# A change to a kernel

A Trainium2 kernel in raw Bass. Each change is traced through the code before it is run; then its result is given, and at the end why.

## The inputs

The reference program's inputs, by name, type and shape:

~~~text
L0_attn_x: float32 [16, 512, 128]
L0_attn_Wq: float32 [128, 128]
L0_attn_bq: float32 [128]
L0_attn_Wk: float32 [128, 128]
L0_attn_bk: float32 [128]
L0_attn_Wv: float32 [128, 128]
L0_attn_bv: float32 [128]
L0_attn_Wo: float32 [128, 128]
L0_attn_bo: float32 [128]
L0_ffn_gate_w: float32 [8, 128]
L0_ffn_w1: float32 [8, 512, 128]
L0_ffn_w2: float32 [8, 128, 512]
L0_ffn_w3: float32 [8, 512, 128]
~~~

## The kernel

This version passes the check below. Parts that the changes do not touch are left out, as marked.

~~~python
from contextlib import ExitStack
import numpy as np
import concourse.bass as bass
from concourse import mybir
P = 128
NB, L, D = 16, 512, 128
NH = 16
DK = D // NH
NT = NB * L
QC = L // P
HG = 4
NG = NH // HG
VW = 32
PARTS = 3
KR = PARTS * PARTS * DK
MR = 2
E, F = 8, 512
FC = F // P
HALVES = 2
TK = HALVES * P
REGION = NT + TK
FULL = 2 * NT // TK - (E - 1)
TILES = FULL + (2 * NT - FULL * TK) // P + E - 1
ROUTED = NB - 3
FIRST = 2 * ROUTED * L // TK - (E - 1)
ROW = 132
# ... lines 27 to 32 left out
def layer(nc, xT, x, wqT, wkT, wvT, woT, bq, bk, bv, bo, gateT, w1T, w3T, w2T, out):
# ... lines 34 to 37 left out
    rows_d = nc.dram_tensor("rows_d", [E * REGION + E * TK, ROW], f32).ap()
# ... lines 39 to 42 left out
    with ctx:
        def sb(name, shape, dt=f32):
            return ctx.enter_context(nc.sbuf_tensor(name + "_sb", shape, dt))
        def sem(name):
            return ctx.enter_context(nc.semaphore(name))
        regions = [sb(f"region{n}", [P, E * F]) for n in range(4)]
        QS = [regions[n][:, :].bitcast(bf16).rearrange("p (h q) -> p h q", h=NH) for n in (0, 1)]
        KS = [regions[n][:, :].bitcast(bf16).rearrange("p (h q) -> p h q", h=NH) for n in (2, 3)]
# ... lines 51 to 69 left out
        VE = [sb(f"values{n}", [P, QC, NH, VW]) for n in range(2)]
# ... lines 71 to 75 left out
        TN = sb("TN", [P, NG, L // VW, VW])
        recips = sb("recips", [P, 2, NG * QC * HG])
        T1, T2 = (sb(n, [P, NG, L // VW, DK]) for n in ("T1", "T2"))
        attn = sb("attn", [P, L // VW, NG, DK])
# ... lines 80 to 89 left out
        mags = sb("magnitudes", [P, QC, E])
        rank = sb("rank", [P, QC])
        H = sb("H", [P, 2, QC, E])
        Hs = sb("Hs", [P, QC, E])
        place = sb("place", [P, QC, E])
        dist = sb("dist", [P, 2, QC, E])
        absl = sb("absl", [P, QC, E])
        factor = sb("factor", [P, 2, QC, E])
        kept = sb("kept", [P, 2, QC, E])
        expd = sb("expd", [P, 2, QC, E])
        wsum = sb("wsum", [P, 2, QC])
        prefix = sb("prefix", [P, 2, QC, E])
        offs = sb("offs", [P, QC + 1, E])
        pos = [sb(f"pos{n}", [P, 2, QC], i32) for n in range(2)]
# ... lines 104 to 109 stand in the diff
        f_stats = sb("final_stats", [P, 2, QC, 6])
        partition = sb("partition", [P, 1])
        tab = sb("tab", [1, 5, TILES])
        tabc = sb("tabc", [1, 7, E])
        padded = sb("padded", [1, 2, 2 * E])
        tabi, end_i = sb("tabi", [1, E], i32), sb("end_i", [1, E], i32)
        row0_i = sb("row0_i", [1, TILES], i32)
        woff_i = sb("woff_i", [1, TILES], i32)
        def psum(name, banks):
            return ctx.enter_context(nc.psum_tensor(name, [P, banks, L], f32))
        mx_ps = [psum(f"mx_ps{n}", 2) for n in range(2)]
        ring_ps = [psum(f"ring_ps{n}", 1) for n in range(3)]
        acc_ps = psum("acc_ps", 1)
        def carve(n, at, words):
            return pt_flat[n][:, at:at + words]
        RING, YRING = 6, 3
        values_flat = VE[0][:, :, :, :].rearrange("p c h v -> p (c h v)")
        XG = [values_flat[:, n * HALVES * ROW:(n + 1) * HALVES * ROW].rearrange("p (w r) -> p w r", w=HALVES)
# ... lines 128 to 133 stand in the diff
        HH = [carve(0, at + n * FC * TK, FC * TK).rearrange("p (c q) -> p c q", c=FC) for n in range(2)]
        at += 2 * FC * TK
# ... lines 136 to 142 stand in the diff
        FRING, RRING = 6, 4
        def carve3(n):
            return carve(1, n * L, L).rearrange("p (c d) -> p c d", c=QC)
        Y0, Y1 = ([carve3(FRING * k + n) for n in range(FRING)] for k in range(2))
        RES = [carve3(2 * FRING + n) for n in range(RRING)]
        sum_ps = [mx_ps[n // 2][:, n % 2, :] for n in range(4)]
        s_weights_qk, s_weights_qk_last = sem("weights_qk"), 16 * 2
        s_biases_qk = sem("biases_qk")
        s_weights, s_weights_last = sem("weights"), 16 * 8
        s_const, s_woh = sem("constants"), sem("halved_wo")
        s_pre, s_logits, s_mags = sem("gate_sum_step"), sem("logits_done"), sem("magnitudes_done")
        s_ones, s_const_dve = sem("rows_of_ones"), sem("constants_dve")
        s_pool_const, s_warm = sem("pool_constant"), sem("functions_loaded")
        s_xT, s_x = [sem(f"xT_loaded{n}") for n in range(2)], sem("x_loaded")
        s_split, s_split_step = sem("qk_split"), sem("qk_split_step")
        s_k0_split, s_k0_step = sem("first_k_split"), sem("first_k_split_step")
        s_parts_stored = [sem(f"{n}_parts_stored") for n in "qk"]
        s_qk_loaded, UNIT_LOADS = [sem(f"qk_loaded{n}") for n in range(2 * NG)], 16 * 2 * PARTS
        s_v_step = sem("values_without_key0")
        s_mx_ready, s_mx_done = sem("mx_ready"), sem("mx_done")
        s_m_split, s_m_split_step = sem("m_split"), sem("m_split_step")
        s_m_loaded = [sem(f"m_loaded{n}") for n in range(2)]
        s_ring_ready, s_ring_done = sem("ring_ready"), sem("ring_done")
        s_pv_ready, s_acc_drained = sem("pv_ready"), sem("acc_drained")
        s_norm, s_at = sem("norm_step"), sem("attn_transposed")
        s_xb, s_ysum = sem("x_plus_bo"), sem("residual_sum")
        s_ln, s_rstd = sem("ln_step"), sem("rstd_done")
        s_rt, s_expd, s_offs = sem("route_step"), sem("expd_done"), sem("offsets_step")
        s_sent_step, s_scattered = sem("sent_x"), sem("scattered")
        s_tab, s_tab_done = sem("table_step"), sem("table_done")
# ... lines 173 to 179 stand in the diff
        s_y_out = [sem(f"y_scattered{n}") for n in range(YRING)]
        s_f_in = [sem(f"final_loaded{n}") for n in range(FRING)]
        s_f_step, s_f_rstd, s_f_sum = sem("final_step"), sem("final_rstd"), sem("final_sum")
        s_f_norm = sem("final_norm")
        s_f_stored = [sem(f"final_stored{n}") for n in range(RRING)]
        s_f_vareps = sem("final_vareps")
        UNITS, STEPS = NB * NG, 2 * QC
        PERIODS = range(-3 * NG, NB * NG)
        def is_unit(u):
            return 0 <= u < UNITS
        def is_seq(b):
            return 0 <= b < NB
        BEHIND = {(0, 5): ("px", -2), (1, 3): ("v0", 1), (1, 5): ("v1", 1), (2, 3): ("wo0", -1), (2, 5): ("wo1", -1),
                  (3, 1): ("q", 3), (3, 5): ("k", 3)}
# ... lines 194 to 213 left out
        TAIL_RING = {(1, 1): ("px", NB - 2), (4, 0): ("wo0", NB - 1), (4, 1): ("wo1", NB - 1),
                     (15, 1): ("px", NB - 1)}
        TAIL = ring_count
        for what in TAIL_RING.values():
            ring_at[what] = ring_count
            ring_count += 1
        def bank_of(n):
            return ring_ps[n % 3 if n < TAIL else 2][:, 0, :]
        def qk_loaded(u):
            return s_qk_loaded[u % (2 * NG)], UNIT_LOADS * (u // (2 * NG) + 1)
        def split_no(b, which):
            return 2 * b + which - (b > 0)
        def split_done(b, which):
            return (s_k0_split, 1) if (b, which) == (0, 1) else (s_split, split_no(b, which) + 1)
        def halves(t):
# ... lines 229 to 234 stand in the diff
            return 0 <= t < TILES
        SPARE, SENT = 16, 16 * 2 * QC
        NORM, LN, RT, SENT_STEPS, OFFS = 6, 2 * QC, 20, QC + 3, QC + 1
        block = ctx.enter_context(nc.Block())
        @block.sync
        def _(sp):
            def load_xT(b):
                if is_seq(b - 2):
                    sp.wait_ge(s_ring_ready, ring_at["v1", b - 2] + 1)
                sp.dma_start(xT_sb[b % 2][:, :], xT[:, b * L:(b + 1) * L]).then_inc(s_xT[b % 2], 16)
            load_xT(0)
            for dst, src in ((wq_sb, wqT), (wk_sb, wkT)):
                sp.dma_start(dst[:, :], src).then_inc(s_weights_qk, 16)
            for dst, src in ((wvg_sb[:, 0:D], wvT), (gate_sb[:, :], gateT)):
                sp.dma_start(dst, src).then_inc(s_weights, 16)
            for j in range(HG):
                sp.dma_start(wo_sb[VW * j:VW * (j + 1), :],
# ... lines 252 to 258 left out
            def store_parts(b, which):
# ... lines 260 to 263 left out
                sp.dma_start(parts_d[b % 2, which].rearrange("t d (h q) -> (d h) t q", q=L),
                             qk_parts[which][:, :, :]).then_inc(s_parts_stored[which], 16)
            def load_qk(u):
                b, g = divmod(u, NG)
                if g == 0:
                    sp.wait_ge(s_parts_stored[0], 16 * (b + 1))
                    sp.wait_ge(s_parts_stored[1], 16 * (b + 1))
# ... lines 271 to 277 left out
                for a in range(PARTS):
# ... lines 279 to 282 left out
                    sp.dma_start(KS[b % 2][rows, HG * g:HG * (g + 1), :],
# ... lines 284 to 296 left out
            for p in PERIODS:
# ... lines 298 to 304 left out
                if g == 2:
                    if is_seq(b + 2):
                        store_parts(b + 2, 1)
                    if 2 < b + 3 < NB:
                        load_xT(b + 3)
                if (b, g) in ((-2, 2), (-1, 0)):
                    load_xT(b + 3)
                if is_unit(p + 6):
                    load_qk(p + 6)
                if UNITS - 2 * NG < p <= UNITS - NG:
                    load_weights(p - 1, s_w13, (W1, w1T), (W3, w3T))
                elif p > UNITS - NG:
                    load_weights(p - 1, s_w2, (W2, w2T))
            def pad_end(e):
                sp.wait_ge(s_ends, 1)
                end = sp.value_load(end_i[0:1, e:e + 1], min_val=0, max_val=E * REGION - TK)
                sp.dma_start(rows_d[bass.ds(end, P), :], padrow[:, :]).then_inc(s_pad, 16)
            load_x(NB - 1)
# ... lines 323 to 330 stand in the diff
                elif t == FIRST:
# ... lines 332 to 342 stand in the diff
            def final_load(b):
                if b >= FRING:
                    sp.wait_ge(s_f_sum, b - FRING + 1)
                for s, rows in enumerate((Y0, Y1)):
                    sp.dma_start(rows[b % FRING], y_f[s, b]).then_inc(s_f_in[b % FRING], 16)
            def final_store(b):
                sp.wait_ge(s_f_norm, b + 1)
                sp.dma_start(out_f[b], RES[b % RRING]).then_inc(s_f_stored[b % RRING], 16)
            for b in range(FRING):
                final_load(b)
            for b in range(NB + 3):
                if b + FRING < NB:
                    final_load(b + FRING)
                if b >= 3:
                    final_store(b - 3)
            for b in range(NB - RRING, NB):
                sp.wait_ge(s_f_stored[b % RRING], 16 * (b // RRING + 1))
        @block.tensor
        def _(pe):
# ... lines 362 to 366 left out
            def maxima(u, k):
# ... lines 368 to 374 left out
                for i in range(2):
                    c = 2 * (k % 2) + i
                    last = nc.tensor.matmul(mx_ps[n % 2][:, i, :], QS[b % 2][0:KR, h, P * c:P * (c + 1)],
                                            KS[b % 2][0:KR, h, :], start=True, stop=True)
                last.then_inc(s_mx_ready, 1)
            def scores(u, i):
# ... lines 381 to 385 left out
                nc.tensor.matmul(bank, KS[b % 2][0:KR + MR, h, P * c:P * (c + 1)],
                                 QS[b % 2][0:KR + MR, h, :], start=True, stop=True).then_inc(s_ring_ready, 1)
            def values(u, c):
                b, g = divmod(u, NG)
                if c == 0:
                    if u > 0:
                        pe.wait_ge(s_acc_drained, u)
                    pe.wait_ge(s_ring_done, ring_at["st", u, 15] + 1)
                    pe.wait_ge(s_v_step, 3 * (b + 1))
                for j in range(HG):
                    last = nc.tensor.matmul(acc_ps[VW * j:VW * (j + 1), 0, :], VE[b % 2][:, c, HG * g + j, :],
                                            PT[u % 2][:, j, c, :], start=(c == 0), stop=(c == QC - 1))
                if c == QC - 1:
                    last.then_inc(s_pv_ready, 1)
# ... lines 400 to 404 left out
            def behind(name, b):
                bank = ring_bank(name, b)
                if name == "q":
                    pe.wait_ge(s_xT[b % 2], 16 * (b // 2 + 1))
                    last = nc.tensor.matmul(bank, wq_sb[:, :], xT_sb[b % 2][:, :], start=True, stop=True)
                elif name == "k":
                    last = nc.tensor.matmul(bank, wk_sb[:, :], xT_sb[b % 2][:, :], start=True, stop=True)
                elif name == "gc":
# ... lines 413 to 417 left out
                    last = nc.tensor.transpose(bank[:, 2 * P:3 * P], bo_sb[:, :], ident[:, :])
                elif name == "gw":
                    pe.wait_ge(s_ring_done, ring_at["gc", b] + 1)
                    for n in range(2):
                        last = nc.tensor.matmul(bank[:, E * n:E * (n + 1)], ysum[:, n, :], wvg_sb[:, D:D + E],
                                                start=True, stop=True)
                elif name in ("v0", "v1"):
                    for i in range(QC // 2):
                        c = QC // 2 * int(name[1:]) + i
                        last = nc.tensor.matmul(bank[:, (D + E) * i:(D + E) * (i + 1)], xT_sb[b % 2][:, P * c:P * (c + 1)],
                                                wvg_sb[:, :], start=True, stop=True)
                elif name in ("wo0", "wo1"):
# ... lines 430 to 432 left out
                    for i in range(QC // 2):
                        c = QC // 2 * int(name[2:]) + i
                        last = nc.tensor.matmul(bank[:, (D + E) * i:(D + E) * (i + 1)], attnT[:, P * c:P * (c + 1)],
                                                wog_sb[:, :], start=True, stop=True)
                elif name == "px":
                    pe.wait_ge(s_rt, RT * b + 12)
                    nc.tensor.matmul(bank[:, 0:QC * E], upper[:, :], Hs[:, :, :], start=True, stop=True)
                    last = nc.tensor.matmul(bank[:, QC * E:2 * QC * E], ones[:, :], Hs[:, :, :],
                                            start=True, stop=True)
                last.then_inc(s_ring_ready, 1)
            pe.wait_ge(s_weights_qk, s_weights_qk_last)
            for p in PERIODS:
                b, g = divmod(p, NG)
                for k in range(STEPS):
# ... lines 447 to 449 left out
                        maxima(p + 2, k)
                    if p + 2 in (0, 1):
                        for n in range(2):
                            nc.tensor.matmul(acc_ps[:, 0, :], QS[0][0:KR, HG * (p + 2), 0:P],
                                             KS[0][0:KR, HG * (p + 2), :], start=True, stop=True)
                    if is_unit(p):
                        scores(p, 2 * k + 1)
                    if is_unit(p - 1) and k % 2 == 1:
                        values(p - 1, k // 2)
                    if k == 1 and is_unit(p + 1):
                        negmax_to_rows(p + 1)
                    if (p, k) in ONCE:
                        behind(*ONCE[p, k])
                    if (g, k) in BEHIND:
# ... lines 464 to 477 stand in the diff
                for c in range(FC):
                    n = P * halves(t)
                    last = nc.tensor.matmul(up_ps[:, c, 0:n], W1T[t % 2][:, P * c:P * (c + 1)], XGT[t % 2][:, 0:n],
                                            start=True, stop=True)
                last.then_inc(s_up, 1)
            def tile_lin(t):
                pe.wait_ge(s_w_copied, 2 * t + 2)
                if t >= 1:
                    pe.wait_ge(s_h, t)
                for c in range(FC):
                    n = P * halves(t)
                    last = nc.tensor.matmul(lin_ps[:, c, 0:n], W3T[t % 2][:, P * c:P * (c + 1)], XGT[t % 2][:, 0:n],
                                            start=True, stop=True)
                last.then_inc(s_lin, 1)
            def tile_down(t):
                if t == FIRST:
                    pe.wait_ge(s_tab_done, 3)
                expert = pe.value_load(woff_i[0:1, t:t + 1], min_val=0, max_val=(E - 1) * F)
# ... lines 496 to 507 stand in the diff
                if t == 0:
                    for c in (0, 1) if place == 0 else (2, 3):
                        values(UNITS - 1, c)
                if (t, place) in TAIL_RING:
                    behind(*TAIL_RING[t, place])
# ... lines 513 to 532 stand in the diff
                    pe.wait_ge(s_f_norm, b - 3)
                for n, part in enumerate((Y0, Y1)):
                    last = nc.tensor.matmul(sum_ps[b % 4], ident[:, :], part[b % FRING].rearrange("p c d -> p (c d)"),
                                            start=(n == 0), stop=(n == 1))
                last.then_inc(s_f_sum, 1)
        @block.scalar
        def _(act):
            for dst, src in ((bq_sb, bq), (bk_sb, bk)):
                nc.scalar.dma_start(dst[:, :], src).then_inc(s_biases_qk, 16)
            act.wait_ge(s_pool_const, 1)
            nc.scalar.activation(warm[:, :], ones[:, 0:1], ACT.Identity).then_inc(s_warm, 1)
            act.wait_ge(s_biases_qk, 16 * 2)
            def ring_bank(*what):
                act.wait_ge(s_ring_ready, ring_at[what] + 1)
# ... lines 547 to 596 left out
            def load_first_queries(u):
                act.wait_ge(s_parts_stored[0], 16)
# ... lines 599 to 628 left out
                            behind(name, b + off)
                            if (name, b + off) == ("v1", 0):
                                for u in (2, 3):
                                    load_first_queries(u)
                    if (g, k) == (3, 6) and is_seq(b - 1):
                        magnitudes(b - 1)
                    if (g, k) == (0, 4) and is_seq(b - 2):
                        routing_exp(b - 2)
            def copy_weights(t):
                if t >= 2:
                    act.wait_ge(s_lin, t - 1)
                if t == FIRST:
                    act.wait_ge(s_tab_done, 3)
                expert = act.value_load(woff_i[0:1, t:t + 1], min_val=0, max_val=(E - 1) * F)
# ... lines 643 to 650 stand in the diff
            act.wait_ge(s_tab_done, 1)
# ... lines 652 to 659 stand in the diff
                act.wait_ge(s_up, t + 1)
                if t == 0:
# ... lines 662 to 669 stand in the diff
                    routing_exp(NB - 2 if t == 1 else NB - 1)
                for place in range(2):
                    if (t, place) in TAIL_RING:
                        behind(*TAIL_RING[t, place])
            for b in range(NB):
                act.wait_ge(s_f_rstd, 3 * (b + 1))
                if b >= RRING:
                    act.wait_ge(s_f_stored[b % RRING], 16 * (b // RRING))
                for c in range(QC):
                    last = nc.scalar.activation(RES[b % RRING][:, c, :], sum_ps[b % 4][:, P * c:P * (c + 1)], ACT.Identity,
                                                scale=f_rstd[:, b % 2, c:c + 1], bias=f_shift[:, b % 2, c:c + 1])
                last.then_inc(s_f_norm, 1)
        @block.vector
        def _(dve):
# ... lines 684 to 691 left out
            def clear(n):
# ... lines 693 to 695 left out
                cst(V.tensor_scalar(VE[n][:, 0, :, 2 * DK + 1], VE[n][:, 0, :, 2 * DK + 1], notkey0[:, 0:1],
                                    None, ALU.mult))
# ... lines 698 to 718 left out
            def sums_by_query(u):
# ... lines 720 to 723 left out
                V.transpose(TN[:, g, :, :].rearrange("p c v -> p (c v)"), acc_ps[:, 0, :]).then_inc(s_acc_drained, 1)
# ... lines 725 to 727 left out
            def reciprocals(b):
                dve.wait_ge(s_acc_drained, NG * (b + 1))
                V.scalar_tensor_tensor(out=r2, in0=z, scalar=1e-9, in1=z2, op0=ALU.mult, op1=ALU.max)\
# ... lines 731 to 755 left out
            def route(rb, part):
# ... lines 757 to 759 left out
                def best(s, step):
                    V.tensor_reduce(top[:, s, :], LL[:, s, :, :], axis=AXX, op=ALU.max).then_inc(s_rt, 1)
                    rt(step + 1)
                    V.scalar_tensor_tensor(out=dist[:, s, :, :], in0=LL[:, s, :, :], scalar=-1.0,
                                           in1=per_chunk(top[:, s, :]), op0=ALU.mult, op1=ALU.add).then_inc(s_rt, 1)
                def first_of_best(s, step):
                    rt(step)
                    V.scalar_tensor_tensor(out=absl[:, :, :], in0=dist[:, s, :, :], scalar=0.0, in1=rev[:, :, :],
                                           op0=ALU.is_equal, op1=ALU.mult).then_inc(s_rt, 1)
# ... lines 769 to 774 left out
                elif part == 1:
# ... lines 776 to 778 left out
                    V.scalar_tensor_tensor(out=L2, in0=H1, scalar=-BIG, in1=L1,
                                           op0=ALU.mult, op1=ALU.add).then_inc(s_rt, 1)
                    rt(6)
                    best(1, 6)
                elif part == 2:
# ... lines 784 to 787 left out
                    V.tensor_tensor(Hs[:, :, :], H1, H2, ALU.add).then_inc(s_rt, 1)
                elif part == 3:
# ... lines 790 to 793 left out
                    V.scalar_tensor_tensor(out=kept[:, :, :, :], in0=factor[:, :, :, :], scalar=JITTER2,
                                           in1=dist[:, :, :, :], op0=ALU.mult, op1=ALU.is_ge).then_inc(s_rt, 1)
                elif part == 4:
                    rt(14)
                    dve.wait_ge(s_expd, rb + 1)
                    V.tensor_tensor(factor[:, :, :, :], kept[:, :, :, :], expd[:, :, :, :], ALU.mult)\
                     .then_inc(s_rt, 1)
                    rt(15)
                    V.tensor_reduce(wsum[:, :, :], factor[:, :, :, :], axis=AXX, op=ALU.add).then_inc(s_rt, 1)
# ... lines 803 to 807 left out
                else:
                    dve.wait_ge(s_offs, OFFS * (rb + 1))
                    V.tensor_tensor(place[:, :, :], prefix[:, 0, :, :], offs[:, 0:QC, :], ALU.add).then_inc(s_rt, 1)
                    rt(18)
                    V.tensor_tensor(factor[:, :, :, :], H[:, :, :, :], per_choice(place[:, :, :]), ALU.mult)\
# ... lines 813 to 826 left out
            def running_sum():
                of, into = padded[:, 0, :], padded[:, 1, :]
                tb(V.tensor_copy(of[:, E:2 * E], tiles))
                for shift in (1, 2):
                    tb(V.tensor_tensor(into[:, E:2 * E], of[:, E:2 * E], of[:, E - shift:2 * E - shift], ALU.add))
                    of, into = into, of
                tb(V.tensor_tensor(cum, of[:, E:2 * E], of[:, E - 4:2 * E - 4], ALU.add))
            def tile_places(first, last):
                ge, gn = tile_by_expert(first, last)
                which = slice(first, last)
                no = tab[:, 4, 0:last - first]
                def by_tile(x):
                    return x.unsqueeze(1).to_broadcast([1, last - first, E])
                tb(V.tensor_scalar(move, tiles, -1.0, None, ALU.mult))
                tb(V.tensor_tensor(move, move, start, ALU.subtract))
                tb(V.tensor_tensor(move[:, 0:E - 1], move[:, 0:E - 1], start[:, 1:E], ALU.add))
                tb(V.tensor_tensor(ge, tile_no[:, 0:last - first].unsqueeze(2).to_broadcast([1, last - first, E]),
                                   by_tile(cum), ALU.is_ge))
                tb(V.tensor_reduce(expert[:, which], ge, axis=AXX, op=ALU.add))
                tb(V.tensor_tensor(gn, ge, by_tile(move), ALU.mult))
                tb(V.tensor_reduce(no, gn, axis=AXX, op=ALU.add))
            def tile_rows(first, last, rows):
                which = slice(first, last)
                no = tab[:, 4, 0:last - first]
                tb(V.tensor_tensor(no, tile_no[:, 0:last - first], no, ALU.add))
                tb(V.tensor_tensor(no, no, start[:, 0:1].to_broadcast([1, last - first]), ALU.add))
                tb(V.tensor_scalar(row0[:, which], expert[:, which], float(REGION), None, ALU.mult))
                tb(V.scalar_tensor_tensor(out=row0[:, which], in0=no, scalar=float(rows), in1=row0[:, which],
                                          op0=ALU.mult, op1=ALU.add))
                tb(V.tensor_copy(row0_i[:, which], row0[:, which]))
                tb(V.tensor_scalar(woff[:, which], expert[:, which], float(E - 1), float(F), ALU.min, ALU.mult))
                V.tensor_copy(woff_i[:, which], woff[:, which]).then_inc(s_tab_done, 1)
            def take(n):
# ... lines 860 to 862 left out
                tb(V.tensor_tensor(taken, taken, upto, ALU.add))
            def first_tables():
                dve.wait_ge(s_parts_stored[0], 16 * NB)
# ... lines 866 to 870 left out
                whole_tiles(cnt, TK)
                running_sum()
                tile_places(0, FIRST)
                tile_rows(0, FIRST, TK)
                take(FIRST)
            def full_by_expert():
                tb(V.tensor_tensor(cnt, offs[0:1, QC, :], eoff[0:1, :], ALU.subtract))
                whole_tiles(cnt, TK)
# ... lines 879 to 881 left out
            def rest_by_expert():
                tb(V.tensor_scalar_add(cnt, cnt, float(P - 1)))
                whole_tiles(cnt, P)
                tb(V.tensor_scalar(start, taken, float(HALVES), None, ALU.mult))
                tb(V.tensor_tensor(tiles, tiles, start, ALU.subtract))
                running_sum()
            for p in PERIODS:
                b, g = divmod(p, NG)
                for k in range(STEPS):
# ... lines 891 to 906 left out
                    if (p, k) == (UNITS - 2, 2):
                        first_tables()
            def tail(t):
                if t == 0:
                    sums_by_query(UNITS - 2)
                    route(NB - 2, 0)
                    route(NB - 2, 1)
                elif t == 1:
                    sums_by_query(UNITS - 1)
                    reciprocals(NB - 1)
                    route(NB - 2, 2)
                    route(NB - 2, 3)
                elif t == 2:
                    route(NB - 2, 4)
                elif t == 3:
                    attn_to_rows(NB - 1)
                elif t == 4:
                    route(NB - 2, 5)
                elif t == 6:
                    ln_stats(NB - 1)
                    ln_moments(NB - 1)
                elif t in (12, 13):
                    route(NB - 1, 2 * (t - 12))
                    route(NB - 1, 2 * (t - 12) + 1)
                elif t == 15:
                    route(NB - 1, 4)
                elif t == 19:
                    route(NB - 1, 5)
                elif t == 20:
                    V.tensor_copy(end_i[:, :], offs[0:1, QC, :]).then_inc(s_ends, 1)
                elif t == 22:
                    full_by_expert()
                elif t == 24:
                    tile_places(FIRST, FULL)
                elif t == 26:
                    tile_rows(FIRST, FULL, TK)
                elif t == 28:
                    take(FULL - FIRST)
                elif t == 30:
                    rest_by_expert()
                elif t == 32:
# ... lines 948 to 972 stand in the diff
                    dve.wait_ge(s_f_step, 2 * QC * (b - 1))
                for c in range(QC):
                    V.bn_stats(f_stats[:, b % 2, c, :], sum_ps[b % 4][:, P * c:P * (c + 1)]).then_inc(s_f_step, 1)
                if b >= 2:
                    dve.wait_ge(s_f_rstd, 3 * (b - 1))
                for c in range(QC):
                    dve.wait_ge(s_f_step, 2 * QC * b + c + 1)
                    V.bn_aggr(f_meanvar[:, b % 2, c, :], f_stats[:, b % 2, c, :]).then_inc(s_f_step, 1)
                dve.wait_ge(s_f_step, 2 * QC * (b + 1))
                V.tensor_scalar(f_vareps[:, b % 2, :], f_meanvar[:, b % 2, :, 1], EPS, None, ALU.add)\
                 .then_inc(s_f_vareps, 1)
        @block.gpsimd
        def _(pool):
            G = nc.gpsimd
# ... lines 987 to 996 left out
            cst(G.tensor_scalar(centre[:, :], ident[:, :], -1.0 / D, 2.0, ALU.add, ALU.mult))
# ... lines 998 to 1000 left out
            cst(G.iota(eoff[:, :], pattern=[[REGION // 64, E]], base=0, channel_multiplier=0,
                       allow_small_or_imprecise_dtypes=True))
            cst(G.tensor_scalar(eoff[:, :], eoff[:, :], 64.0, None, ALU.mult))
# ... lines 1004 to 1008 left out
            cst(G.iota(tab[:, 0, :], pattern=[[1, TILES]], base=0, channel_multiplier=0,
# ... lines 1010 to 1021 left out
            def split_qk(b, which):
# ... lines 1023 to 1025 left out
                if b > 0:
                    pool.wait_ge(s_parts_stored[which], 16 * b)
# ... lines 1028 to 1034 left out
            def values_without_key0(b):
# ... lines 1036 to 1039 left out
                G.tensor_tensor(VEb[:, :, :, 0:DK], VEb[:, :, :, DK:2 * DK],
                                bv_sb[:, :].rearrange("p (h d) -> p h d", h=NH).unsqueeze(1)
                                           .to_broadcast([P, QC, NH, DK]), ALU.add).then_inc(s_v_step, 1)
                pool.wait_ge(s_v_step, 3 * b + 1)
                G.tensor_scalar(VEb[:, 0, :, DK:2 * DK], VEb[:, 0, :, 0:DK], notkey0[:, 0:1], None,
                                ALU.mult).then_inc(s_v_step, 1)
                G.tensor_copy(VEb[:, 1:QC, :, DK:2 * DK], VEb[:, 1:QC, :, 0:DK]).then_inc(s_v_step, 1)
            def normalise(b):
# ... lines 1048 to 1050 left out
                def per_head(n):
                    return recips[:, n, :].unsqueeze(2).to_broadcast([P, NG * L // VW, DK])
                pool.wait_ge(s_norm, NORM * b + 3)
                G.tensor_tensor(by_head(T1), SUMS[:, :, 0:DK], per_head(0), ALU.mult).then_inc(s_norm, 1)
                G.tensor_tensor(by_head(T2), SUMS[:, :, DK:2 * DK], per_head(1), ALU.mult).then_inc(s_norm, 1)
# ... lines 1056 to 1058 left out
                G.tensor_tensor(attn[:, :, :, :].rearrange("p c g d -> p g c d"), T1[:, :, :, :], T2[:, :, :, :],
                                ALU.add).then_inc(s_norm, 1)
            def add_bo(b):
# ... lines 1062 to 1064 left out
                G.tensor_tensor(x_sb[:, :, :], x_sb[:, :, :],
                                bo_sb[:, :].unsqueeze(1).to_broadcast([P, QC, D]), ALU.add).then_inc(s_xb, 1)
            def residual(b):
# ... lines 1068 to 1070 left out
                G.tensor_tensor(pregate[:, :, :], attn_out[:, :, D:D + E], xgate[b % 3][:, :, :], ALU.add)\
# ... lines 1072 to 1075 left out
                G.tensor_tensor(ysum[:, :, :], attn_out[:, :, 0:D], x_sb[:, :, :], ALU.add).then_inc(s_ysum, 1)
            def inverse_deviation(b):
                pool.wait_ge(s_ln, LN * (b + 1))
                G.tensor_scalar(rstd[:, :], meanvar[:, :, 1], EPS, 4.0, ALU.add, ALU.mult).then_inc(s_rstd, 1)
                pool.wait_ge(s_rstd, 2 * b + 1)
                pool.wait_ge(s_pre, 2 * b + 1)
                G.tensor_tensor(pregate[:, :, :], pregate[:, :, :],
                                bog_sb[:, :].unsqueeze(1).to_broadcast([P, QC, E]), ALU.add).then_inc(s_pre, 1)
# ... lines 1084 to 1089 left out
                G.tensor_tensor(LL[:, 0, :, :], pregate[:, :, :],
                                rstd[:, :].unsqueeze(2).to_broadcast([P, QC, E]), ALU.mult).then_inc(s_logits, 1)
            def send_x(b):
# ... lines 1093 to 1096 left out
                for c in range(QC):
                    G.tensor_scalar(first[:, c, :], ysum[:, c, :], meanvar[:, c, 0:1], rstd[:, c:c + 1],
                                    ALU.subtract, ALU.mult).then_inc(s_sent_step, 1)
# ... lines 1100 to 1104 left out
                G.tensor_scalar(dest[:, :, :], dest[:, :, :], float(L), None, ALU.add).then_inc(s_sent_step, 1)
            def count_rows(b):
# ... lines 1107 to 1114 left out
                for c in range(QC):
                    pool.wait_ge(s_offs, OFFS * b + 1 + c)
                    G.tensor_tensor(offs[:, c + 1, :], offs[:, c, :], prefix[:, 1, c, :], ALU.add).then_inc(s_offs, 1)
            def scatter(b, s, chunks=range(QC)):
                pool.wait_ge(s_rt, RT * (b + 1))
                pool.wait_ge(s_sent_step, SENT_STEPS * (b + 1))
                for c in chunks:
                    G.indirect_dma_start(rows_d, bass.IndirectOffsetOnAxis(ap=pos[b % 2][:, s, c:c + 1], axis=0),
                                         XE[b % 2][:, c, s, :], None).then_inc(s_scattered, 16)
            r = E * REGION
            G.dma_start(rows_d[r:r + E * TK, :].rearrange("(e p) w -> p e w", p=P),
                        padrow[:, :].unsqueeze(1).to_broadcast([P, E * HALVES, ROW])).then_inc(s_scattered, 16)
            for p in PERIODS:
# ... lines 1128 to 1155 left out
                if g == 3:
                    if is_seq(b - 1):
                        send_x(b - 1)
                    if b == NB - 1:
# ... lines 1160 to 1163 left out
            def tail(t):
                b = NB - 1
                if t == 0:
                    add_bo(b)
                elif t == 1:
                    normalise(b)
                elif t == 2:
                    count_rows(b - 1)
                elif t == 5:
                    residual(b)
                elif t == 7:
                    inverse_deviation(b)
                elif t == 17:
                    send_x(b)
                elif t == 18:
                    count_rows(b)
                elif 20 <= t < 20 + 2 * QC:
                    scatter(b, *chunk(t - 20))
                if 6 <= t < 6 + 2 * QC:
                    scatter(b - 1, *chunk(t - 6))
            for t in range(TILES):
                tail(t)
                pool.wait_ge(s_y, t + 1)
                for w in range(halves(t)):
                    G.indirect_dma_start(y_d, bass.IndirectOffsetOnAxis(
                        ap=XG[t % RING][:, w, D:D + 1].bitcast(i32), axis=0), YO[t % YRING][:, w, :], None,
                        bounds_check=2 * NT - 1, oob_is_err=False).then_inc(s_y_out[t % YRING], 16)
            for b in range(NB):
# ... lines 1192 to 1195 left out
                G.tensor_scalar(f_negmean[:, n, :], f_meanvar[:, n, :, 0], -1.0, None, ALU.mult).then_inc(s_f_rstd, 1)
# ... lines 1197 to 1199 left out
                G.tensor_tensor(f_shift[:, n, :], f_negmean[:, n, :], f_rstd[:, n, :], ALU.mult).then_inc(s_f_rstd, 1)
# ... lines 1201 to 1205 left out
def kernel(**inputs):
# ... lines 1207 to 1229 left out
    return r.results[0]["out"].reshape(NB, L, D)
~~~

## The check

Each version is built for the chip and then run in the instruction-level simulator with its race detector on. The run must end, and the outputs must be finite and agree with the reference within bounds. A version can fail by a data race, a semaphore race, a deadlock, NaN or inf, wrong values, a read of memory that it has not written, or a refusal by the build. The simulator fills memory that was never written with NaN and refuses most reads of bytes that still belong to an earlier tile.

## Change 1, to the kernel above

~~~diff
--- before.py
+++ after.py
@@ -104,6 +104,7 @@
         dest = sb("dest", [P, 2, QC])
         XE = [sb(f"sent{n}", [P, QC, 2, ROW]) for n in range(2)]
         padrow = sb("padrow", [P, ROW])
+        row_blocks = sb("row_blocks", [P, 2 * TK])
         f_meanvar = sb("final_meanvar", [P, 2, QC, 2])
         f_vareps, f_negmean, f_rstd, f_shift = (sb(f"final_{n}", [P, 2, QC])
                                                 for n in ("vareps", "negmean", "rstd", "shift"))
@@ -128,6 +129,9 @@
               for n in range(RING)]
         parts_flat = [t[:, :, :].rearrange("p t q -> p (t q)").bitcast(f32) for t in qk_parts]
         XGT = [parts_flat[1][:, n * TK:(n + 1) * TK] for n in range(2)]
+        XB = [row_blocks[:, 0:TK], row_blocks[:, TK:2 * TK],
+              values_flat[:, RING * HALVES * ROW:RING * HALVES * ROW + TK], parts_flat[1][:, 2 * TK:3 * TK]]
+        BRING = len(XB)
         at = 0
         SG = [carve(0, at + n * FC * TK, FC * TK).rearrange("p (c q) -> p c q", c=FC) for n in range(2)]
         at += 2 * FC * TK
@@ -136,7 +140,7 @@
         YO = [carve(0, at + n * TK, TK).rearrange("p (w d) -> p w d", w=HALVES) for n in range(YRING)]
         W1T, W3T = ([t[:, :] for t in ts] for ts in (xT_sb, full))
         up_ps, lin_ps = (mx_ps[n][:, :, :].rearrange("p k (c q) -> p (k c) q", q=TK) for n in range(2))
-        xgt_ps, y_ps = ring_ps[0][:, 0, :], ring_ps[1][:, 0, :]
+        xgt_ps, y_ps = ring_ps[0][:, 0, :], [ring_ps[1][:, 0, :], acc_ps[:, 0, :]]
         def tile_by_expert(first, last):
             words = (last - first) * E
             return [parts_flat[0][0:1, n * words:(n + 1) * words].rearrange("p (t e) -> p t e", e=E) for n in range(2)]
@@ -173,7 +177,8 @@
         s_ends, s_pad = sem("expert_ends"), sem("padding_stored")
         s_w13, s_w2 = sem("expert_weights_in"), sem("expert_weights_out")
         s_xg = [sem(f"xg_loaded{n}") for n in range(RING)]
-        s_xgt_ready, s_xgt = sem("xgt_ready"), sem("xgt_drained")
+        s_xb_in = [sem(f"row_blocks_loaded{n}") for n in range(BRING)]
+        s_turned, s_xgt_ready, s_xgt = sem("rows_turned"), sem("xgt_ready"), sem("xgt_drained")
         s_up, s_lin, s_silu, s_h = sem("up_ready"), sem("lin_ready"), sem("silu_done"), sem("h_done")
         s_w_copied = sem("tile_weights_copied")
         s_y_ready, s_y = sem("y_ready"), sem("y_drained")
@@ -229,6 +234,8 @@
             return HALVES if t < FULL else 1
         def rows_in(t):
             return s_xg[t % RING], 16 * (t // RING + 1)
+        def blocks_in(t):
+            return s_xb_in[t % BRING], 16 * (P // VW) * (t // BRING + 1)
         def rows_out(t):
             return s_y_out[t % YRING], 16 * sum(halves(n) for n in range(t % YRING, t + 1, YRING))
         def is_tile(t):
@@ -323,8 +330,26 @@
             sp.wait_ge(s_scattered, SPARE + SENT * ROUTED)
             sp.wait_ge(s_tab_done, 1)
             sp.wait_ge(s_pv_ready, UNITS - NG)
+            def first_row(t):
+                return sp.value_load(row0_i[0:1, t:t + 1], min_val=0, max_val=E * REGION + (E - 1) * TK)
+            def load_blocks(t):
+                if t >= BRING:
+                    sp.wait_ge(s_turned, t - BRING + 1)
+                elif t == BRING - 1:
+                    sp.wait_ge(s_parts_stored[1], 16 * NB)
+                row = first_row(t)
+                for i in range(P // VW):
+                    sp.dma_start(XB[t % BRING][VW * i:VW * (i + 1), :].rearrange("s (j r) -> s j r", r=VW),
+                                 rows_d[bass.ds(row, TK), VW * i:VW * (i + 1)].rearrange("(j s) r -> s j r", s=VW))\
+                      .then_inc(s_xb_in[t % BRING], 16)
+            def load_rows(t):
+                if t >= RING:
+                    sp.wait_ge(*rows_out(t - RING))
+                row = first_row(t)
+                sp.dma_start(XG[t % RING][:, 0:halves(t), :], rows_d[bass.ds(row, P * halves(t)), :]
+                             .rearrange("(w p) r -> p w r", p=P)).then_inc(s_xg[t % RING], 16)
             for t in range(TILES):
-                if t == RING:
+                if t == BRING:
                     load_weights(UNITS - 1, s_w2, (W2, w2T))
                 elif RING + 21 <= t < RING + 21 + E:
                     pad_end(t - RING - 21)
@@ -332,11 +357,11 @@
                     sp.wait_ge(s_scattered, SPARE + SENT * NB)
                     sp.wait_ge(s_pad, 16 * E)
                     sp.wait_ge(s_tab_done, 3)
-                if t >= RING:
-                    sp.wait_ge(*rows_out(t - RING))
-                row = sp.value_load(row0_i[0:1, t:t + 1], min_val=0, max_val=E * REGION + (E - 1) * TK)
-                sp.dma_start(XG[t % RING][:, 0:halves(t), :], rows_d[bass.ds(row, P * halves(t)), :]
-                             .rearrange("(w p) r -> p w r", p=P)).then_inc(s_xg[t % RING], 16)
+                if t < FULL:
+                    load_blocks(t)
+                for n in range(t - 2 if t <= FULL else t, t - 1 if t < FULL else t + 1):
+                    if is_tile(n):
+                        load_rows(n)
             for t in range(TILES - YRING, TILES):
                 sp.wait_ge(*rows_out(t))
             sp.wait_ge(s_pv_ready, UNITS)
@@ -464,14 +489,17 @@
                         name, off = BEHIND[g, k]
                         if is_seq(b + off):
                             behind(name, b + off)
-            def tile_in(t):
+            def small_tile_in(t):
                 pe.wait_ge(*rows_in(t))
                 for w in range(halves(t)):
                     last = nc.tensor.transpose(xgt_ps[:, TK * (t % 2) + P * w:TK * (t % 2) + P * (w + 1)],
                                                XG[t % RING][:, w, 0:P], ident[:, :])
                 last.then_inc(s_xgt_ready, 1)
             def tile_up(t):
-                pe.wait_ge(s_xgt, t + 1)
+                if t < FULL:
+                    pe.wait_ge(s_turned, t + 1)
+                else:
+                    pe.wait_ge(s_xgt, t - FULL + 1)
                 pe.wait_ge(s_w_copied, 2 * t + 1)
                 if t >= 1:
                     pe.wait_ge(s_silu, t)
@@ -496,12 +524,13 @@
                 if t == 0:
                     pe.wait_ge(s_w2, 16 * NG)
                 pe.wait_ge(s_h, t + 1)
+                if t == 1:
+                    pe.wait_ge(s_acc_drained, UNITS)
                 if t >= 2:
                     pe.wait_ge(s_y, t - 1)
                 for w in range(halves(t)):
-                    at = TK * (t % 2) + D * w
                     for c in range(FC):
-                        last = nc.tensor.matmul(y_ps[:, at:at + D], HH[t % 2][:, c, P * w:P * (w + 1)],
+                        last = nc.tensor.matmul(y_ps[t % 2][:, D * w:D * (w + 1)], HH[t % 2][:, c, P * w:P * (w + 1)],
                                                 W2[:, bass.ds(expert + c * D, D)], start=(c == 0), stop=(c == FC - 1))
                 last.then_inc(s_y_ready, 1)
             def beside(t, place):
@@ -513,20 +542,19 @@
             pe.wait_ge(s_tab_done, 1)
             pe.wait_ge(s_ring_done, TAIL)
             pe.wait_ge(s_mx_done, STEPS * UNITS)
-            tile_in(0)
             for t in range(TILES + 1):
                 if is_tile(t):
                     tile_up(t)
                 beside(t, 0)
-                if is_tile(t + 1):
-                    tile_in(t + 1)
+                if FULL <= t + 1 < TILES:
+                    small_tile_in(t + 1)
+                if is_tile(t):
+                    tile_lin(t)
                 if is_tile(t - 1):
                     tile_down(t - 1)
-                if is_tile(t):
-                    tile_lin(t)
                 beside(t, 1)
             for n in range(IDLE):
-                nc.tensor.matmul(acc_ps[:, 0, :], KS[1][:, 0, 0:P], KS[1][:, 0, :], start=True, stop=True)
+                nc.tensor.matmul(ring_ps[2][:, 0, :], KS[1][:, 0, 0:P], KS[1][:, 0, :], start=True, stop=True)
             for b in range(NB):
                 pe.wait_ge(s_f_in[b % FRING], 16 * 2 * (b // FRING + 1))
                 if b >= 4:
@@ -643,8 +671,8 @@
                 for to, held in ((W1T, W1), (W3T, W3)):
                     nc.scalar.activation(to[t % 2], held[:, bass.ds(expert, F)], ACT.Copy, scale=2.0)\
                       .then_inc(s_w_copied, 1)
-            def tile_in(t):
-                act.wait_ge(s_xgt_ready, t + 1)
+            def small_tile_in(t):
+                act.wait_ge(s_xgt_ready, t - FULL + 1)
                 n = P * halves(t)
                 nc.scalar.activation(XGT[t % 2][:, 0:n], xgt_ps[:, TK * (t % 2):TK * (t % 2) + n], ACT.Copy)\
                   .then_inc(s_xgt, 1)
@@ -652,8 +680,6 @@
             act.wait_ge(s_w13, 16 * 2 * NG)
             act.wait_ge(*split_done(NB - 1, 1))
             copy_weights(0)
-            act.wait_ge(s_parts_stored[1], 16 * NB)
-            tile_in(0)
             for t in range(TILES):
                 if is_tile(t + 1):
                     copy_weights(t + 1)
@@ -662,8 +688,8 @@
                     act.wait_ge(s_pv_ready, UNITS - 1)
                 n = P * halves(t)
                 nc.scalar.activation(SG[t % 2][:, :, 0:n], up_ps[:, :, 0:n], ACT.Silu).then_inc(s_silu, 1)
-                if is_tile(t + 1):
-                    tile_in(t + 1)
+                if FULL <= t + 1 < TILES:
+                    small_tile_in(t + 1)
                 if t == 10:
                     magnitudes(NB - 1)
                 if t in (1, 13):
@@ -948,25 +974,38 @@
                     tile_places(FULL, TILES)
                 elif t == 34:
                     tile_rows(FULL, TILES, P)
+            def turn_rows(t):
+                dve.wait_ge(*blocks_in(t))
+                if t == 0:
+                    dve.wait_ge(s_parts_stored[1], 16 * NB)
+                if t >= 2:
+                    dve.wait_ge(s_lin, t - 1)
+                V.transpose(XGT[t % 2][:, :], XB[t % BRING]).then_inc(s_turned, 1)
+            turn_rows(0)
             for t in range(TILES + 1):
-                tail(t)
-                if is_tile(t - 1):
-                    dve.wait_ge(s_y_ready, t)
-                    if t - 1 >= YRING:
-                        dve.wait_ge(*rows_out(t - 1 - YRING))
-                    for w in range(halves(t - 1)):
-                        at = TK * ((t - 1) % 2) + D * w
-                        row = XG[(t - 1) % RING][:, w, :]
-                        last = V.scalar_tensor_tensor(out=YO[(t - 1) % YRING][:, w, :], in0=y_ps[:, at:at + D],
-                                                      scalar=row[:, D + 1:D + 2], in1=row[:, 0:D],
-                                                      op0=ALU.mult, op1=ALU.add)
-                    last.then_inc(s_y, 1)
+                if t == 0:
+                    tail(t)
+                if t + 1 < FULL:
+                    turn_rows(t + 1)
+                if t > 0:
+                    tail(t)
                 if is_tile(t):
                     dve.wait_ge(s_silu, t + 1)
                     dve.wait_ge(s_lin, t + 1)
                     n = P * halves(t)
                     V.tensor_tensor(HH[t % 2][:, :, 0:n], lin_ps[:, :, 0:n], SG[t % 2][:, :, 0:n], ALU.mult)\
                      .then_inc(s_h, 1)
+                if is_tile(t - 1):
+                    dve.wait_ge(*rows_in(t - 1))
+                    dve.wait_ge(s_y_ready, t)
+                    if t - 1 >= YRING:
+                        dve.wait_ge(*rows_out(t - 1 - YRING))
+                    for w in range(halves(t - 1)):
+                        row = XG[(t - 1) % RING][:, w, :]
+                        last = V.scalar_tensor_tensor(out=YO[(t - 1) % YRING][:, w, :], in0=y_ps[(t - 1) % 2][:, D * w:D * (w + 1)],
+                                                      scalar=row[:, D + 1:D + 2], in1=row[:, 0:D],
+                                                      op0=ALU.mult, op1=ALU.add)
+                    last.then_inc(s_y, 1)
             for b in range(NB):
                 dve.wait_ge(s_f_sum, b + 1)
                 if b >= 2:
~~~

### Trace

1. Hunks in order.
- `row_blocks`: 512 new fp32 words per partition.
- `XB`: four buffers (two in `row_blocks`, one in `VE[0]` at words 1584 to 1840, one in `parts_flat[1]` at 512 to 768), with `BRING` = 4.
- `y_ps`: a list of two banks, `ring_ps[1]` and `acc_ps`.
- New semaphores `s_xb_in` (four) and `s_turned`, and the helper `blocks_in`.
- SP: `load_blocks` and a delayed `load_rows`; the last W2 piece moves to t=4.
- PE: `tile_in` becomes `small_tile_in` for t>=57; `tile_up` waits on `s_turned`; `tile_down` takes a new bank and an `s_acc_drained` wait; `tile_lin` goes before `tile_down`; the idle matmuls go to `ring_ps[2]`.
- ACT: the `s_parts_stored[1]` wait and `tile_in(0)` go; counts shift by FULL.
- DVE: `turn_rows`; H(t) now precedes y(t-1); a `rows_in` wait is added.

2. Numbers. FULL = 64-7 = 57, FIRST = 52-7 = 45, TILES = 57+14+7 = 78, UNITS = 64, RING = 6.

3. Does the block transpose yield the right XGT? The DMA puts `rows_d[row+32j+s, 32i+r]` at partition 32i+s, column 32j+r. The Trainium skill says the Vector transpose works in independent 32×32 blocks, so out[32i+r, 32j+s] holds row 32j+s, feature 32i+r. That is the full transpose of a 256-row tile, and columns stop at 128, below ROW. Input and output start at partition 0 in SBUF and both are fp32. The values match.

4. Extents. `VE[0]` has 4·16·32 = 2048 words and XB[2] ends at 1840. A parts buffer is 128 partitions by 3·512 bf16 = 768 words (the store rearranges `(d h) t q`), and XB[3] ends at 768, after XGT's 512. The largest row is E*REGION+7*TK, and 256 more ends exactly at the tensor's end. The SBUF total cannot be formed because declarations are left out; growth is 2 KiB.

5. Who owned these bytes before? `VE[0]` last served sequence 14, units 56 to 59; SP's `sp.wait_ge(s_pv_ready, UNITS - NG)` (60) precedes every load. XB[3] is guarded by `elif t == BRING - 1: sp.wait_ge(s_parts_stored[1], 16 * NB)`. XGT's first write is now on DVE, with its own wait on that semaphore at t=0. ACT loses its wait, but its first XGT write is for tile 57, long after.

6. XB reuse. Each load raises its semaphore by 4·16 = 64, and `blocks_in` asks 64·(t//4+1): t=0 64, t=4 128, t=56 960. Load 4 waits `s_turned` >= 1, so turn 0 has already consumed its count. Two generations never share the semaphore in flight, the hazard the Trainium skill describes for DMA counts.

7. SP row loads. t=0 and 1 give negative n or nothing valid; t=2 loads 0; t=56 loads 54; t=57 gives range(55, 58); t=58 gives 58; t=77 gives 77. Each tile is loaded once, so the `rows_in` counts hold. At t=45 the FIRST waits come before blocks 45, and rows 43 simply follow them.

8. Can SP wait on work that needs SP? DVE's y(0), at t=1, needs blocks 2 and rows 0, both issued by SP t=2 with no tile wait. Down(0) needs W2, loaded at SP t=4; before it only XB[3]'s store wait stands. Load 4 needs turn 0; load 6 needs turn 2, which needs lin(0), not down. At t=8 rows 6 wait for out(0). At t=57 rows 57 wait for out(51), which needs PE trip 52, before any small tile. Rows 61 wait for out(55), whose PE trip 56 needs only rows 57. At t=45 SP waits for table 3, from DVE `tail(34)`, while blocks up to 44 are in. `pad_end` at 27 needs `tail(20)`. `load_weights`' inner wait is left out.

9. Does placing `turn_rows(0)` before `tail(0)` block? It needs SP past `s_pv_ready` 60, table 1 and 13 scattered sequences, all made in the main loop. The inner wait of `load_x(NB - 1)` is left out. PE's values(63) needs `s_acc_drained` 63 from `tail(0)`, and up(0) needs turn 0 only. Turn 2 needs lin(0), which follows values c=0,1 and hence `tail(0)`; then `tail(1)` gets `s_pv_ready` 64 after beside(0,1). The order goes forward.

10. PE and DVE swap. PE trip t: up(t), lin(t), down(t-1). DVE: H(t), then y(t-1). lin(t) waits `s_h` >= t, which is H(t-1) from the previous DVE trip; down(t-1) waits the same count; H(t) needs lin(t), issued before down(t-1). No cycle. At t=78 only down(77) and y(77) remain.

11. Does H(t) overwrite HH[t%2] before down(t-2) reads it? H(t) no longer follows y(t-1). However y(t-2), one DVE trip earlier, waited `dve.wait_ge(s_y_ready, t)` with that trip's t, namely t-1, so down(t-2) is complete. SG[t%2] is safe too: up(t) follows lin(t-1), which waited for H(t-2).

12. Banks for y. Down(t) can now run beside y(t-1). The Trainium skill calls one bank and quadrant shared by PE write and DVE read a collision; even and odd tiles now use different banks. Down(t) waits `s_y` >= t-1, so y(t-2) has left the bank. For t=1 `acc_ps` must be free of unit 63: `pe.wait_ge(s_acc_drained, UNITS)`, met in DVE `tail(1)`, and PE reaches down(1) in trip 2. `ring_ps[1]` is free through `pe.wait_ge(s_ring_done, TAIL)`. The two halves w run as complete groups in turn, so clearing bits harms no open group.

13. Idle matmuls in `ring_ps[2]`: its last tail user is px of sequence 15 at t=15. Its drain feeds the counts behind table 3, which PE awaits at FIRST. `acc_ps` would hold y(77); this bank does not.

14. XGT. turn(t) waits `s_lin` >= t-1, so lin(t-2) has read the buffer. For tile 57 ACT writes XGT[1] after `copy_weights(57)`, which waits `s_lin` >= 56, so lin(55) is done. `s_xgt` and `s_xgt_ready` start at 1 for tile 57 on both sides. From tile 58 on, PE's transposes for t+1 follow up(t)'s `s_xgt` wait, so ACT has left `ring_ps[0]`; for tile 57 the bank is free through `pe.wait_ge(s_ring_done, TAIL)`.

15. Removed PE wait on `rows_in` for full tiles. DVE reads XG's residual and weight columns; the new `dve.wait_ge(*rows_in(t - 1))` covers that, and Pool's index read follows `s_y`. XG reuse waits `rows_out`.

16. Pool's tail needs `s_y` t before `tail(t)`, met at the end of DVE trip t; DVE's consumers (`tail(3)` of Pool 1, `tail(4)` of 2, `tail(6)` of 5, `tail(12)` of 7, `tail(19)` of 18) sit at least one trip later. No new loop arises.

17. Weighing: every moved ordering has a closing wait. The riskiest access is HH's overwrite by H(t) ahead of y(t-1), closed by y(t-2)'s `s_y_ready` wait. What remains open is the left-out SBUF total and the left-out waits inside `load_x` and `load_weights`. The forecast is a pass.

Verdict before the run: it passes the check (chance of passing: 86 in 100).

### Result

The version passed the check.

## Why change 1 passed

A near version failed with a data race:

~~~text
PsumBankConflict: PSUM bank conflict (core 0): PE WRITE(ring_ps1) and the earlier DVE READ(ring_ps1) both use PSUM bank 5, partitions 0-31, and nothing orders them: the earlier instruction is DVE instruction #1105 and engine PE is only synchronized with DVE instructions through #1103.
[cut]
~~~

From that version to this one:

~~~diff
--- before.py
+++ after.py
@@ -141,5 +141,5 @@
         W1T, W3T = ([t[:, :] for t in ts] for ts in (xT_sb, full))
         up_ps, lin_ps = (mx_ps[n][:, :, :].rearrange("p k (c q) -> p (k c) q", q=TK) for n in range(2))
-        xgt_ps, y_ps = ring_ps[0][:, 0, :], ring_ps[1][:, 0, :]
+        xgt_ps, y_ps = ring_ps[0][:, 0, :], [ring_ps[1][:, 0, :], acc_ps[:, 0, :]]
         def tile_by_expert(first, last):
             words = (last - first) * E
@@ -525,10 +525,11 @@
                     pe.wait_ge(s_w2, 16 * NG)
                 pe.wait_ge(s_h, t + 1)
+                if t == 1:
+                    pe.wait_ge(s_acc_drained, UNITS)
                 if t >= 2:
                     pe.wait_ge(s_y, t - 1)
                 for w in range(halves(t)):
-                    at = TK * (t % 2) + D * w
                     for c in range(FC):
-                        last = nc.tensor.matmul(y_ps[:, at:at + D], HH[t % 2][:, c, P * w:P * (w + 1)],
+                        last = nc.tensor.matmul(y_ps[t % 2][:, D * w:D * (w + 1)], HH[t % 2][:, c, P * w:P * (w + 1)],
                                                 W2[:, bass.ds(expert + c * D, D)], start=(c == 0), stop=(c == FC - 1))
                 last.then_inc(s_y_ready, 1)
@@ -554,5 +555,5 @@
                 beside(t, 1)
             for n in range(IDLE):
-                nc.tensor.matmul(acc_ps[:, 0, :], KS[1][:, 0, 0:P], KS[1][:, 0, :], start=True, stop=True)
+                nc.tensor.matmul(ring_ps[2][:, 0, :], KS[1][:, 0, 0:P], KS[1][:, 0, :], start=True, stop=True)
             for b in range(NB):
                 pe.wait_ge(s_f_in[b % FRING], 16 * 2 * (b // FRING + 1))
@@ -1001,7 +1002,6 @@
                         dve.wait_ge(*rows_out(t - 1 - YRING))
                     for w in range(halves(t - 1)):
-                        at = TK * ((t - 1) % 2) + D * w
                         row = XG[(t - 1) % RING][:, w, :]
-                        last = V.scalar_tensor_tensor(out=YO[(t - 1) % YRING][:, w, :], in0=y_ps[:, at:at + D],
+                        last = V.scalar_tensor_tensor(out=YO[(t - 1) % YRING][:, w, :], in0=y_ps[(t - 1) % 2][:, D * w:D * (w + 1)],
                                                       scalar=row[:, D + 1:D + 2], in1=row[:, 0:D],
                                                       op0=ALU.mult, op1=ALU.add)
~~~

The easiest place to break was the PSUM bank that receives the down product. The change puts H(t) ahead of y(t-1) on DVE. Apart from waits at single tiles, `tile_down` has only `pe.wait_ge(s_h, t + 1)` and `pe.wait_ge(s_y, t - 1)`, which cover H(t) and y(t-2). So down(t) can write while DVE reads y(t-1).

In the starting kernel, y(t-1) stood before H(t) on DVE, so the `s_h` wait also covered that read and one bank sufficed.

The near version kept one bank, `ring_ps[1]`, with `at = TK * (t % 2) + D * w` separating columns only. Its message names `PE WRITE(ring_ps1)` against DVE read #1105, with PE synchronized only through #1103. Likely #1103 is H(t), and #1105 is the second half of y(t-1).

The passing version's `[ring_ps[1][:, 0, :], acc_ps[:, 0, :]]`, used as `y_ps[t % 2]`, gives consecutive tiles separate banks. Then y(t-2) is the last reader of down(t)'s bank, and `s_y` covers it. Unit 63's use of `acc_ps` is closed by `pe.wait_ge(s_acc_drained, UNITS)`.

The deciding rule comes from the message and the Trainium skill's PSUM page: two engines need ordering per bank and quadrant, and disjoint columns do not help.

The trace in hindsight. Step 12 decided it: it saw that down(t) may run beside y(t-1), that the banks now differ, and that `s_y` >= t-1 frees the bank. Step 17 instead ranked HH's overwrite as riskiest; step 11 closes that correctly, and the near run faulted at step 12's place.

Step 9 is false in "up(0) needs turn 0 only": `tile_up` also has `pe.wait_ge(s_w_copied, 2 * t + 1)`, which is 1 for tile 0.

Step 13 rests partly on left-out drain code; steps 8 and 9 leave inner waits of `load_weights` and `load_x` open, and step 4 the space total. The pass settles these for the simulator and build, not for a chip.

To carry over. When a reorder moves a PSUM read behind the instruction whose semaphore used to imply it, recompute which read each remaining wait covers, and check whether the next PE write shares that read's bank and quadrant rather than only its columns.
